# A change to a kernel

A Trainium2 kernel in raw Bass. Each change is traced through the code before it is run; then its result is given, and at the end why.

## The inputs

From the reference program:

~~~python
kernel_name = 'mk_xattn_ffn_d2_seqx_r8_f819a9'
~~~

The reference program's inputs, by name, type and shape:

~~~text
x: float32 [16, 128, 128]
ctx_1024: float32 [16, 77, 128]
fside_Bx16xSxS2_0: float32 [16, 16, 128, 77]
mask_Bx16xSxS2_bk0: bool [16, 16, 128, 77]
L0_xattn_Wq: float32 [1024, 128]
L0_xattn_Wk: float32 [1024, 128]
L0_xattn_Wv: float32 [1024, 128]
L0_xattn_Wo: float32 [128, 1024]
L0_xattn_bo: float32 [128]
L0_ffn_wqkv: float32 [2, 128, 1536]
L0_ffn_q_scale: float32 [2, 64]
L0_ffn_k_scale: float32 [2, 64]
L0_ffn_wo: float32 [2, 512, 128]
L0_ffn_ln_g: float32 [2, 128]
L0_ffn_ln_b: float32 [2, 128]
L0_ffn_w1: float32 [2, 128, 682]
L0_ffn_b1: float32 [2, 682]
L0_ffn_w2: float32 [2, 341, 128]
L0_ffn_b2: float32 [2, 128]
L1_xattn_Wq: float32 [128, 128]
L1_xattn_bq: float32 [128]
L1_xattn_Wk: float32 [128, 128]
L1_xattn_bk: float32 [128]
L1_xattn_Wv: float32 [128, 128]
L1_xattn_bv: float32 [128]
L1_xattn_Wo: float32 [128, 128]
L1_xattn_bo: float32 [128]
L1_ffn_clip_x: float32 [1]
L1_ffn_clip_down: float32 [1]
L1_ffn_w_gate: float32 [352, 128]
L1_ffn_w_up: float32 [352, 128]
L1_ffn_w_down: float32 [128, 352]
~~~

## The kernel

This version passes the check below. Parts that the changes do not touch are left out, as marked.

~~~python
from contextlib import ExitStack
import concourse.bass as bass
from concourse import mybir
ALU = mybir.AluOpType
ACT = mybir.ActivationFunctionType
AX = mybir.AxisListType
F32 = mybir.dt.float32
BF16 = mybir.dt.bfloat16
U8 = mybir.dt.uint8
MASKED = -1.0e30
LN_EPS = 1e-5
WINDOW = 64
# ... lines 13 to 15 left out
def need(eng, sem, value):
    if not isinstance(value, int) or value > 0:
        eng.wait_ge(sem, value)
# ... lines 19 to 26 left out
class Core:
    def __init__(self, nc, ctx, B, T, D, M):
        self.nc, self.sems, self.kept = nc, [], []
        self.B, self.T, self.D, self.M = B, T, D, M
# ... lines 31 to 36 left out
        self.half = self.sb(ctx, "half", [128, 32])
# ... lines 38 to 40 left out
        self.bank = [ctx.enter_context(nc.psum_tensor(f"bank{i}", [128, 512], F32)) for i in range(8)]
    def sb(self, ctx, name, shape, dt=F32):
        return ctx.enter_context(self.nc.sbuf_tensor(name, shape, dt))
    def sem(self, name):
        self.sems.append(self.nc.alloc_semaphore(name=name))
        return self.sems[-1]
# ... lines 47 to 58 left out
        self.core, self.ctx, self.name = core, ctx, name
# ... lines 60 to 71 left out
        D, T, DH = core.D, core.T, dram["cos"].shape[2]
# ... lines 73 to 87 left out
class FfnWeights(Weights):
    def __init__(self, core, ctx, dram, layer):
        super().__init__(core, ctx, f"c{layer}")
        D, T = core.D, core.T
# ... lines 92 to 94 left out
        self.sizes = [min(self.W, self.HID - c * self.W) for c in range(self.CH)]
# ... lines 96 to 101 left out
    def load(self, sp, dram):
# ... lines 103 to 107 left out
        for c, n in enumerate(self.sizes):
# ... lines 109 to 115 left out
        D = core.D
# ... lines 117 to 123 left out
class QuantisedWeights(Weights):
    QMAX = 127.0
    ROUND = 1.5 * 2.0 ** 23
    def __init__(self, core, ctx, dram):
        super().__init__(core, ctx, "e")
        D, I = core.D, dram["w_gate"].shape[0]
        self.CH = CH = -(-I // 128)
        self.sizes = [min(128, I - 128 * c) for c in range(CH)]
# ... lines 132 to 141 left out
    def fill(self, pool):
        for i in range(2):
            self.core.nc.gpsimd.memset(self.wgu[self.sizes[-1]:128, i, self.CH - 1, :], 1.0).then_inc(self.filled, 1)
            pool.wait_ge(self.filled, i + 1)
    def load(self, sp, dram):
# ... lines 147 to 149 left out
        for i, w in enumerate(("w_gate", "w_up")):
            for c, n in enumerate(self.sizes):
# ... lines 152 to 156 left out
    def quantise(self, dve, part):
        nc, CH, D = self.core.nc, self.CH, self.core.D
        rows = self.wgu[:, :, :, :].rearrange("i w c d -> i (w c) d")
        wd = self.wd[:, :]
        if part == 0:
# ... lines 162 to 164 left out
        if part == 1:
            nc.vector.tensor_reduce(self.top[:, 2 * CH:], wd, AX.X, ALU.max, apply_absolute_value=True).then_inc(self.steps, 1)
            dve.wait_ge(self.steps, 2)
            nc.vector.tensor_scalar(self.scale[:, :], self.top[:, :], 1.0 / self.QMAX, None, ALU.mult).then_inc(self.steps, 1)
            dve.wait_ge(self.steps, 3)
            nc.vector.reciprocal(self.inv[:, :], self.scale[:, :]).then_inc(self.steps, 1)
            nc.vector.tensor_scalar(self.diag[:, :], self.core.eye[:, :], self.scale[:, 2 * CH:], None,
                                    ALU.mult).then_inc(self.steps, 1)
        if part == 2:
            dve.wait_ge(self.steps, 5)
            nc.vector.tensor_tensor(rows, rows, self.inv[:, 0:2 * CH].unsqueeze(2).to_broadcast([128, 2 * CH, D]),
                                    ALU.mult).then_inc(self.steps, 1)
        if part == 3:
            nc.vector.tensor_scalar(wd, wd, self.inv[:, 2 * CH:], None, ALU.mult).then_inc(self.steps, 1)
        if part >= 4:
            op0, a, op1, b = ((ALU.max, -self.QMAX - 1.0, ALU.min, self.QMAX),
                              (ALU.add, self.ROUND, ALU.subtract, self.ROUND))[part // 2 - 2]
            tile = (rows, wd)[part % 2]
            dve.wait_ge(self.steps, part + 2)
# ... lines 184 to 193 left out
def cross_attention_0(core, dram, later):
    nc, B, T, D, M = core.nc, core.B, core.T, core.D, core.M
# ... lines 196 to 202 left out
    pj, ps, pt, po = core.bank[0:2], core.bank[2:4], core.bank[4:6], core.bank[6:8]
# ... lines 204 to 206 left out
    def sem(name):
        return core.sem("a_" + name)
# ... lines 209 to 254 left out
    out_full, x_made = sem("out_full"), sem("x_made")
# ... lines 256 to 258 left out
    KT1 = slice(G * M, G * M + M)
    ROW = slice(512 - D, 512)
    def heads(g):
        return slice(G * g, G * g + G)
# ... lines 263 to 268 left out
    with nc.Block() as block:
# ... lines 270 to 304 left out
        def _(pool):
            nc.gpsimd.memset(core.half[:, :], -0.5).then_inc(filled, 1)
# ... lines 307 to 311 left out
            def body(k, par, hk):
                for g in range(NG):
                    b, gg = next_group(k, g)
                    if has(b, B):
                        pool.wait_ge(p_inverse, b * NG + (gg + 1))
                        nc.gpsimd.tensor_tensor(p[:, gg, :, :], p[:, gg, :, :],
                                                rec[:, gg, :].unsqueeze(2).to_broadcast([T, G, M]),
                                                ALU.mult).then_inc(p_normed, 1)
                    b, gg, _, _ = ahead(k, par, hk, g)
                    if has(b, B):
                        pool.wait_ge(s_topped, b * NG + (gg + 1))
                        nc.gpsimd.tensor_tensor(p[:, gg, :, :], p[:, gg, :, :],
                                                top[:, gg, :].unsqueeze(2).to_broadcast([T, G, M]),
                                                ALU.subtract).then_inc(s_shifted, 1)
                    if g == 1 and has(k - 2, B):
                        pool.wait_ge(x_var, k - 1)
                        nc.gpsimd.tensor_tensor(rs1[:, :], ve1[:, :], core.half[:, 0:1], ALU.pow).then_inc(x_root, 1)
                    if isinstance(k, int) and k == 0:
                        four = slice(4 * g, 4 * g + 4)
                        pool.wait_ge(normed, B)
                        pool.wait_ge(wo_loaded, 32)
                        nc.gpsimd.tensor_tensor(x[:, four, :], x[:, four, :], bo[:, :].unsqueeze(1).to_broadcast([T, 4, D]),
                                                ALU.add).then_inc(bo_added, 1)
            sweep(pool, body, **STEPS)
        @block.scalar
        def _(act):
# ... lines 338 to 340 left out
            def body(k, par, hk):
                n, other = k + 1, 1 - par
                for g in range(NG):
# ... lines 344 to 347 left out
                    for i in range(2):
                        four = slice(4 * i, 4 * i + 4)
# ... lines 350 to 353 left out
                        if g == 1 and has(n, B):
                            act.wait_ge(k_full, n * 2 + (i + 1))
                            for r in range(2):
                                rows = slice(DK * r, DK * r + DK)
# ... lines 358 to 379 left out
        def _(dve):
# ... lines 381 to 383 left out
            def body(k, par, hk):
                n, other = k + 1, 1 - par
                for g in range(NG):
# ... lines 387 to 404 left out
                    if g == 1 and has(n, B):
                        dve.wait_ge(k1_full, n + 1)
                        nc.vector.tensor_scalar(core.kT1[:, n, :], ps[1][:, KT1], bk1[:, 0:1], None, ALU.add).then_inc(k1_out, 1)
                    if g == 2 and has(n, B):
                        dve.wait_ge(v1_full, n + 1)
                        nc.vector.tensor_tensor(core.v1[:, n, :], ps[0][0:M, ROW], bv1[:, :], ALU.add)
                    if g == 3 and isinstance(k, int) and k == 1:
                        dve.wait_ge(bo_added, B // 4)
                    if g == 3 and has(k - 1, B):
                        dve.wait_ge(out_full, k)
                        nc.vector.tensor_tensor(x[:, k - 1, :], x[:, k - 1, :], ps[1][:, ROW], ALU.add).then_inc(x_made, 1)
                    if has(b, B):
                        dve.wait_ge(unit_loaded[bp], hb * 48 + 48)
                        need(dve, p_turned, b * NG + (gg + 1 - NG))
                        nc.vector.tensor_tensor(p[:, gg, :, :], ps[gg % 2][:, 0:G * M].rearrange("t (h m) -> t h m", m=M),
                                                gate[:, bp, heads(gg), :], ALU.mult).then_inc(s_gated, 1)
                    b1, g1 = next_group(k, g)
                    if has(b1, B):
                        dve.wait_ge(p_made, b1 * NG + (g1 + 1))
                        nc.vector.tensor_reduce(total[:, g1, :], p[:, g1, :, :], AX.X, ALU.add).then_inc(p_summed, 1)
                    if g == 1 and has(k - 2, B):
                        dve.wait_ge(x_mean, k - 1)
                        nc.vector.tensor_scalar(ve1[:, :], mv1[:, 1:2], LN_EPS, None, ALU.add).then_inc(x_var, 1)
                    if has(b, B):
                        dve.wait_ge(s_gated, b * NG + (gg + 1))
                        nc.vector.scalar_tensor_tensor(p[:, gg, :, :], mask[:, bp, heads(gg), :], MASKED, p[:, gg, :, :],
                                                       ALU.mult, ALU.add).then_inc(s_masked, 1)
# ... lines 432 to 434 left out
                    if g == 2 and has(k - 2, B):
                        dve.wait_ge(x_root, k - 1)
                        nc.vector.tensor_scalar(y[:, k - 2, :], x[:, k - 2, :], mv1[:, 0:1], rs1[:, 0:1],
                                                ALU.subtract, ALU.mult).then_inc(y_made, 1)
# ... lines 439 to 446 left out
        def _(pe):
# ... lines 448 to 469 left out
            def body(k, par, hk):
                n, other = k + 1, 1 - par
                for g in range(NG):
# ... lines 473 to 489 left out
                    if g == 3 and has(k - 1, B):
# ... lines 491 to 495 left out
                        m.then_inc(out_full, 1)
# ... lines 497 to 531 left out
def norm_stream(core, name, y_into_x=False, arrived=None):
    nc, B, D = core.nc, core.B, core.D
# ... lines 534 to 537 left out
    def join(engine, i):
        four = slice(4 * i, 4 * i + 4)
        engine.tensor_tensor(x[:, four, :], x[:, four, :], y[:, four, :], ALU.add).then_inc(added, 1)
    def on_vector(dve, i):
        if i < FOURS:
# ... lines 543 to 556 left out
            nc.vector.tensor_scalar(mv[:, 4 * i:4 * i + 4, 1], mv[:, 4 * i:4 * i + 4, 1], LN_EPS, None,
                                    ALU.add).then_inc(varied, 1)
        if i:
            dve.wait_ge(rooted, i)
            for b in range(4 * i - 4, 4 * i):
                nc.vector.tensor_scalar(y[:, b, :], x[:, b, :], mv[:, b, 0:1], rs[:, b:b + 1],
                                        ALU.subtract, ALU.mult).then_inc(normed, 1)
    def on_pool(pool, i):
# ... lines 565 to 568 left out
        nc.gpsimd.tensor_tensor(rs[:, 4 * i:4 * i + 4], mv[:, 4 * i:4 * i + 4, 1], core.half[:, 0:4],
                                ALU.pow).then_inc(rooted, 1)
    return on_vector, on_pool, normed
def turn_stream(core, name, src, shifted, banks, made=None):
    nc, B, T, D = core.nc, core.B, core.T, core.D
    hT = core.hT
    turned, out = core.sem(name + "_turned"), core.sem(name + "_out")
    lo, hi = slice(0, D // 2), slice(D // 2, D)
# ... lines 577 to 585 left out
    def on_scalar(act, i):
        act.wait_ge(turned, i + 1)
        bank = banks[i][:, :].rearrange("d (b t) -> d b t", t=T)
        if shifted:
            nc.scalar.activation(hT[lo, 4 * i:4 * i + 4, :], bank[lo, :, :], ACT.Copy)
            nc.scalar.activation(hT[hi, 4 * i:4 * i + 4, 1:T], bank[hi, :, 0:T - 1], ACT.Copy).then_inc(out, 1)
        else:
            nc.scalar.activation(hT[:, 4 * i:4 * i + 4, :], bank, ACT.Copy).then_inc(out, 1)
    return on_tensor, on_scalar, out
def local_attention(core, weights, layer):
    nc, B, T, D = core.nc, core.B, core.T, core.D
# ... lines 597 to 603 left out
    b_oT, b_v, b_o, b_q, b_k, b_p = (core.bank[i] for i in (0, 1, 2, 3, 4, 7))
    b_s = core.bank[5:7]
# ... lines 606 to 608 left out
    def sem(name):
        return core.sem(f"b{layer}_{name}")
# ... lines 611 to 646 left out
    out_full, y_made = sem("out_full"), sem("y_made")
    STEPS = dict(first=-1, last=B + 1, steady=3, pairs=(B - 6) // 2)
    with nc.Block() as block:
        @block.gpsimd
        def _(pool):
# ... lines 652 to 656 left out
            def body(k, par, hk):
# ... lines 658 to 660 left out
                for i in range(2):
                    pool.wait_ge(qk_out, n * 2 + (i + 1))
                    need(pool, both_made, k * 2 + (i + 1))
                    for r in range(2):
                        at, of = slice(32 * r, 32 * r + 32), slice(32 - 32 * r, 64 - 32 * r)
                        m = nc.gpsimd.tensor_tensor(tmp[:, i, :, at], raw[:, other, i, :, of],
                                                    tb[:, i, at].unsqueeze(1).to_broadcast([T, H, 32]), ALU.mult)
                    m.then_inc(sin_made, 1)
                pool.wait_ge(bounded, n + 1)
                nc.gpsimd.tensor_tensor(ri[:, other, :, :], ss[:, other, :, :],
                                        core.half[:, 0:2 * H].rearrange("t (i h) -> t i h", i=2),
                                        ALU.pow).then_inc(rooted, 1)
                for i in range(2):
                    pool.wait_ge(both_made, n * 2 + (i + 1))
                    pool.wait_ge(rooted, n + 1)
                    nc.gpsimd.tensor_tensor(rot[:, other, i, :, :], rot[:, other, i, :, :],
                                            ri[:, other, i, :].unsqueeze(2).to_broadcast([T, H, DH]),
                                            ALU.mult).then_inc(rot_made, 1)
            sweep(pool, body, **STEPS)
        @block.scalar
        def _(act):
            act.wait_ge(filled, 3)
            turn_act(act, 0)
            def body(k, par, hk):
# ... lines 685 to 688 left out
                def raw_out(i):
                    bank, full = ((b_q, q_full), (b_k, k_full))[i]
# ... lines 691 to 693 left out
                    nc.scalar.activation(raw[:, other, i, :, :].rearrange("t h d -> t (h d)"), bank[:, :],
# ... lines 695 to 716 left out
                if has(k, B):
# ... lines 718 to 720 left out
                    for r in range(2):
                        rows = slice(64 * r, 64 * r + 64)
# ... lines 723 to 731 left out
        def _(dve):
            def stage(n, place):
                need(dve, v_full, n - 1)
                nc.vector.tensor_scalar(hs[:, place, :], hT[:, n, :], 1.0, None, ALU.mult).then_inc(h_staged, 1)
# ... lines 736 to 738 left out
            nc.vector.tensor_tensor(ta[:, :, :], cos[:, :, :], gain[:, :, :], ALU.mult).then_inc(tables, 1)
            for r in range(2):
                at, of = slice(32 * r, 32 * r + 32), slice(32 - 32 * r, 64 - 32 * r)
                nc.vector.tensor_tensor(tb[:, :, at], sin[:, :, at], gain[:, :, of], ALU.mult).then_inc(tables, 1)
# ... lines 743 to 746 left out
            def body(k, par, hk):
                n, other = k + 1, 1 - par
                def shifted(u, g):
# ... lines 750 to 754 left out
                    nc.vector.tensor_tensor(p[:, g, :, :], s, top[:, g, :].unsqueeze(2).to_broadcast([T, G, T]),
                                            ALU.subtract).then_inc(s_shifted, 1)
                def outputs(g):
# ... lines 758 to 763 left out
                    nc.vector.tensor_tensor(o[:, other, g * G:g * G + G, :], src[:, :, 0:DH],
                                            rec[:, g, :].unsqueeze(2).to_broadcast([T, G, DH]),
                                            ALU.mult).then_inc(o_out, 1)
                if has(k - 1, B):
                    shifted(k - 1, 1)
                if has(n, B):
                    for i in range(2):
                        dve.wait_ge(qk_out, n * 2 + (i + 1))
                        need(dve, q_turned if i == 0 else k_turned, k)
                        nc.vector.tensor_tensor(rot[:, other, i, :, :], raw[:, other, i, :, :],
                                                ta[:, i, :].unsqueeze(1).to_broadcast([T, H, DH]),
                                                ALU.mult).then_inc(cos_made, 1)
# ... lines 776 to 782 left out
                if has(n, B):
                    dve.wait_ge(squared, n + 1)
                    need(dve, rooted, n - 1)
                    nc.vector.tensor_reduce(ss[:, other, :, :], sq[:, :, :, :], AX.X, ALU.add).then_inc(summed, 1)
# ... lines 787 to 790 left out
                if has(n, B):
                    for i in range(2):
                        dve.wait_ge(cos_made, n * 2 + (i + 1))
                        dve.wait_ge(sin_made, n * 2 + (i + 1))
                        nc.vector.tensor_tensor(rot[:, other, i, :, :], rot[:, other, i, :, :], tmp[:, i, :, :],
                                                ALU.add).then_inc(both_made, 1)
                if has(k - 2, B):
                    dve.wait_ge(out_full, k - 1)
                    nc.vector.tensor_tensor(y[:, k - 2, :], y[:, k - 2, :], b_oT[:, 0:D], ALU.add).then_inc(y_made, 1)
# ... lines 800 to 805 left out
        def _(pe):
# ... lines 807 to 809 left out
            def body(k, par, hk):
                n, other = k + 1, 1 - par
                def project(i):
                    bank, out, was, full = ((b_q, qT_out, n - 1, q_full), (b_k, kz_out, k * 2, k_full),
                                            (b_v, v_out, n, v_full))[i]
                    need(pe, out, was)
                    nc.tensor.matmul(bank[:, :], hs[:, other, :], w[:, i * F:i * F + F]).then_inc(full, 1)
# ... lines 817 to 877 left out
                if has(k - 2, B):
# ... lines 879 to 881 left out
                    m.then_inc(out_full, 1)
# ... lines 883 to 889 left out
def local_ffn(core, weights, layer):
    nc, T, D = core.nc, core.T, core.D
# ... lines 892 to 894 left out
    HID, CH, W, sizes = weights.HID, weights.CH, weights.W, weights.sizes
# ... lines 896 to 898 left out
    b_sh, b_hT, b_g, b_a, b_out = core.bank[0], core.bank[1], core.bank[2:4], core.bank[4:6], core.bank[6]
# ... lines 900 to 902 left out
    def sem(name):
        return core.sem(f"c{layer}_{name}")
# ... lines 905 to 916 left out
    out_full, out_added, y_made = sem("out_full"), sem("out_added"), sem("y_made")
    STEPS = dict(first=-1, last=U + 1, steady=2, pairs=(U - 4) // 2)
    def chunk(bank, c):
        return bank[c // 2][0:sizes[c], c % 2 * N:c % 2 * N + N]
    with nc.Block() as block:
        @block.gpsimd
        def _(pool):
            def body(k, par, hk):
                n = k + 1
                if has(n, U):
                    pool.wait_ge(varied, n + 1)
                    nc.gpsimd.tensor_tensor(rs[:, :], mv[:, :, 1], core.half[:, 0:J], ALU.pow).then_inc(rooted, 1)
            sweep(pool, body, **STEPS)
        @block.scalar
        def _(act):
            weights.wait(act)
            def body(k, par, hk):
# ... lines 934 to 939 left out
                if has(k, U):
                    for c in range(CH):
# ... lines 942 to 944 left out
                        nc.scalar.activation(gl[0:sizes[c], c, :], chunk(b_g, c), ACT.Gelu,
                                             bias=b1g[0:sizes[c], c:c + 1]).then_inc(g_out, 1)
# ... lines 947 to 952 left out
        def _(dve):
            weights.wait(dve)
            def body(k, par, hk):
                n, other = k + 1, 1 - par
                if has(n, U):
                    need(dve, turned, k)
                    nc.vector.tensor_scalar(s[:, other, :, 0:D // 2], y[:, bass.ds(n * J, J), 0:D // 2], 1.0, None,
                                            ALU.mult).then_inc(low_made, 1)
# ... lines 961 to 972 left out
                    nc.vector.tensor_scalar(mv[:, :, 1], mv[:, :, 1], LN_EPS, None, ALU.add).then_inc(varied, 1)
                if has(k - 2, U):
                    dve.wait_ge(out_full, k - 1)
                    at = y[:, bass.ds((k - 2) * J, J), :]
                    nc.vector.tensor_tensor(at, at, b_out[:, 0:J * D].rearrange("t (j d) -> t j d", j=J),
                                            ALU.add).then_inc(out_added, 1)
                    dve.wait_ge(out_added, k - 1)
                    nc.vector.tensor_tensor(at, at, b2[:, :].unsqueeze(1).to_broadcast([T, J, D]), ALU.add).then_inc(y_made, 1)
                if has(n, U):
                    dve.wait_ge(rooted, n + 1)
                    for j in range(J):
                        m = nc.vector.tensor_scalar(s[:, other, j, :], s[:, other, j, :], mv[:, j, 0:1], rs[:, j:j + 1],
                                                    ALU.subtract, ALU.mult)
                    m.then_inc(normed, 1)
                if has(k, U):
                    for c in range(CH):
# ... lines 989 to 991 left out
                        if c == 0:
                            need(dve, out_full, k - 1)
                        nc.vector.scalar_tensor_tensor(hh[0:sizes[c], par, c, :], chunk(b_a, c), b1a[0:sizes[c], c:c + 1],
                                                       gl[0:sizes[c], c, :], ALU.add, ALU.mult).then_inc(h_made, 1)
            sweep(dve, body, **STEPS)
        @block.tensor
        def _(pe):
            weights.wait(pe)
            def narrow(j, place):
                for c in range(CH):
                    m = nc.tensor.matmul(b_out[:, j * D:j * D + D], hh[0:sizes[c], place, c, j * T:j * T + T],
                                         w2[0:sizes[c], c, :], start=(c == 0), stop=(c == CH - 1))
                return m
            def body(k, par, hk):
# ... lines 1006 to 1010 left out
                if has(k, U):
                    pe.wait_ge(hT_out, k + 1)
                    for bank, full, at, freed in ((b_g, g_full, HID, g_out), (b_a, a_full, 0, h_made)):
                        need(pe, freed, k * CH)
                        for c in range(CH):
                            m = nc.tensor.matmul(chunk(bank, c), w1[:, at + c * W:at + c * W + sizes[c]], hT[:, par, :])
# ... lines 1017 to 1028 left out
                if has(k - 1, U):
                    narrow(1, other).then_inc(out_full, 1)
            sweep(pe, body, **STEPS)
    core.end_stage(ctx)
def cross_attention_1(core, weights, last):
    nc, B, T, D, M = core.nc, core.B, core.T, core.D, core.M
# ... lines 1035 to 1038 left out
    b_q, b_s, b_pT, b_o, b_oT, b_out = core.bank[2:8]
# ... lines 1040 to 1042 left out
    def sem(name):
        return core.sem("d_" + name)
# ... lines 1045 to 1058 left out
    turn_pe, turn_act, hT_out = turn_stream(core, "d_h", y, False, [core.bank[0], core.bank[1]] * 2, normed)
# ... lines 1060 to 1064 left out
    out_full, x_made = sem("out_full"), sem("x_made")
    x_stats, x_mean, x_var, x_root, y_made = sem("x_stats"), sem("x_mean"), sem("x_var"), sem("x_root"), sem("y_made")
    STEPS = dict(first=-1, last=U + 2, steady=3, pairs=(U - 4) // 2)
    with nc.Block() as block:
        @block.gpsimd
        def _(pool):
            weights.wait(pool)
            for i in range(B // 4 + 1):
                if i < B // 4:
                    norm_pool(pool, i)
                if i:
                    four = slice(4 * i - 4, 4 * i)
                    pool.wait_ge(normed, 4 * i)
                    nc.gpsimd.tensor_tensor(x[:, four, :], x[:, four, :], bo[:, :].unsqueeze(1).to_broadcast([T, 4, D]),
                                            ALU.add).then_inc(bo_added, 1)
            def body(k, par, hk):
                if has(k - 3, U):
                    pool.wait_ge(x_var, k - 2)
                    nc.gpsimd.tensor_tensor(rs[:, :], mv[:, :, 1], core.half[:, 0:J], ALU.pow).then_inc(x_root, 1)
# ... lines 1084 to 1115 left out
        def _(dve):
            norm_dve(dve, 0)
            norm_dve(dve, 1)
            def body(k, par, hk):
                n, other = k + 1, 1 - par
                if has(k, U):
# ... lines 1122 to 1126 left out
                    nc.vector.tensor_scalar(low[:, :], top[:, :], -SCALE, None, ALU.mult).then_inc(s_low, 1)
# ... lines 1128 to 1136 left out
                if has(k - 3, U):
                    dve.wait_ge(x_stats, k - 2)
                    nc.vector.tensor_copy(seen[:, 1:2], eye[:, 0:1])
                    for j in range(J):
                        m = nc.vector.bn_aggr(mv[:, j, :], st[:, j, :])
                    m.then_inc(x_mean, 1)
                    dve.wait_ge(x_mean, k - 2)
                    nc.vector.tensor_scalar(mv[:, :, 1], mv[:, :, 1], LN_EPS, None, ALU.add).then_inc(x_var, 1)
                if has(k - 1, U):
                    dve.wait_ge(o_summed, k)
                    dve.wait_ge(o_full, k)
                    nc.vector.tensor_tensor(o[:, other, :, :], b_o[:, 0:J * D].rearrange("t (j d) -> t j d", d=D),
                                            rec[:, :].unsqueeze(2).to_broadcast([T, J, D]), ALU.mult).then_inc(o_out, 1)
                if isinstance(k, int) and k == 2:
                    dve.wait_ge(bo_added, B // 4)
                if has(k - 2, U):
                    dve.wait_ge(out_full, k - 1)
                    at = x[:, bass.ds((k - 2) * J, J), :]
                    nc.vector.tensor_tensor(at, at, b_out[:, 0:J * D].rearrange("t (j d) -> t j d", d=D),
                                            ALU.add).then_inc(x_made, 1)
                if has(k - 3, U):
                    dve.wait_ge(x_root, k - 2)
                    for j in range(J):
                        b = (k - 3) * J + j
                        m = nc.vector.tensor_scalar(y[:, b, :], x[:, b, :], mv[:, j, 0:1], rs[:, j:j + 1],
                                                    ALU.subtract, ALU.mult)
                    m.then_inc(y_made, 1)
                if isinstance(k, int) and k in (-1, 0, 1):
                    norm_dve(dve, k + 3)
            sweep(dve, body, **STEPS)
        @block.tensor
        def _(pe):
            turn_pe(pe, 0)
            pe.wait_ge(hT_out, 1)
            weights.wait(pe)
            def body(k, par, hk):
                n, other = k + 1, 1 - par
                if has(k - 1, U):
                    pe.wait_ge(p_made, k * J)
                    for j in range(J):
                        m = nc.tensor.transpose(b_pT[0:M, j * T:j * T + T], p[:, other, j, :], eye[:, :])
                    m.then_inc(p_turned, 1)
                if isinstance(k, int) and k == 1:
                    pe.wait_ge(hT_out, 2)
                if has(n, U):
                    need(pe, q_out, n)
                    nc.tensor.matmul(b_q[:, 0:J * T].rearrange("d (j t) -> d j t", t=T), wq[:, :],
                                     hT[:, bass.ds(n * J, J), :]).then_inc(q_full, 1)
                if has(k, U):
                    pe.wait_ge(q_out, k + 1)
                    need(pe, p_made, k * J)
                    for j in range(J):
                        m = nc.tensor.matmul(b_s[:, j * M:j * M + M], qT[:, par, j, :], core.kT1[:, k * J + j, :])
                    m.then_inc(s_full, 1)
                if has(k - 2, U):
                    pe.wait_ge(o_out, k - 1)
                    for j in range(J):
                        m = nc.tensor.transpose(b_oT[:, j * T:j * T + T], o[:, par, j, :], eye[:, :])
                    m.then_inc(o_turned, 1)
                if has(k - 1, U):
                    pe.wait_ge(pT_out, k)
                    need(pe, o_out, k - 1)
                    for j in range(J):
                        m = nc.tensor.matmul(b_o[:, j * D:j * D + D], pT[:, j, :], core.v1[:, (k - 1) * J + j, :])
                    m.then_inc(o_full, 1)
                if has(k - 2, U):
                    pe.wait_ge(oT_out, k - 1)
                    need(pe, x_made, k - 2)
                    for j in range(J):
                        m = nc.tensor.matmul(b_out[:, j * D:j * D + D], oT[:, j, :], wo[:, :])
                    m.then_inc(out_full, 1)
                if isinstance(k, int) and k in (0, 1, 2):
                    turn_pe(pe, k + 1)
                if isinstance(k, int) and k == 2:
                    pe.wait_ge(hT_out, B // 4)
            sweep(pe, body, **STEPS)
    core.end_stage(ctx)
def quantised_ffn(core, weights, out):
    nc, B, T, D = core.nc, core.B, core.T, core.D
    CH, sizes = weights.CH, weights.sizes
# ... lines 1217 to 1222 stand in the diff
    b_g, b_u, b_out = core.bank[2:4], core.bank[4:6], core.bank[6:8]
    ctx = ExitStack()
    def sb(name, shape, dt=F32):
        return core.sb(ctx, "e_" + name, shape, dt)
    def sem(name):
        return core.sem("e_" + name)
    wgu, wd, s_w, diag = weights.wgu, weights.wd, weights.scale, weights.diag
    sig, silu = weights.sigmoid, sb("silu", [128, 2])
    wguT = sb("wguT", [D, 2, CH, 128], BF16)
    wdT = sb("wdT", [128, CH, D], BF16)
    ones = sb("ones", [128, 128])
    s_d = sb("s_d", [T, D])
    near = sb("near", [128, 2])
    far = sb("far", [128, 2])
    s_a = sb("s_a", [128, 2])
    i_a = sb("i_a", [128, 2])
    s_gu = sb("s_gu", [128, 2 * CH])
    t0 = sb("t0", [D, B * T])
    xq = sb("xq", [D, B * T], BF16)
    sl = sb("sl", [128, 2, N])
    us = sb("us", [128, N])
    h = sb("h", [128, CH, B * T])
    near_h = sb("near_h", [128, CH * NT])
    hq = sb("hq", [128, CH, B * T], BF16)
    res = sb("res", [T, 2, PER, D])
    filled, w_turned, w_out = sem("filled"), sem("w_turned"), sem("w_out")
    turn_pe, turn_act, hT_out = turn_stream(core, "e_h", y, False, [core.bank[0], core.bank[1]] * 2)
    d_full = sem("d_full")
    a_near, a_far, a_steps = sem("a_near"), sem("a_far"), sem("a_steps")
    q_scaled, q_rounded, q_made = sem("q_scaled"), sem("q_rounded"), sem("q_made")
    g_full, u_full, g_out, u_out, h_near = sem("g_full"), sem("u_full"), sem("g_out"), sem("u_out"), sem("h_near")
    h_dve, h_pool = sem("h_dve"), sem("h_pool")
# ... lines 1255 to 1263 stand in the diff
    NP = CH * NT
    EVERY = 3
    def by_pool(n):
        return -(-n // EVERY)
# ... lines 1268 to 1282 stand in the diff
            pool.wait_ge(filled, 1)
            nc.gpsimd.memset(near_h[:, :], 0.0).then_inc(filled, 1)
            pool.wait_ge(filled, 2)
            pool.wait_ge(a_near, 1)
            nc.gpsimd.partition_all_reduce(far[:, 0:1], near[:, 0:1], 128, bass.bass_isa.ReduceOp.max).then_inc(a_far, 1)
            for i in range(0, NP, EVERY):
                c, rows, cols = piece(i)
                pool.wait_ge(g_out, i + 1)
                pool.wait_ge(u_out, by_pool(i + 1))
                nc.gpsimd.tensor_tensor(h[rows, c, cols], us[rows, :], sl[rows, i % 2, :], ALU.mult).then_inc(h_pool, 1)
            pool.wait_ge(a_near, 2)
            pool.wait_ge(a_far, 1)
            nc.gpsimd.partition_all_reduce(far[:, 1:2], near[:, 1:2], 128, bass.bass_isa.ReduceOp.max).then_inc(a_far, 1)
            for t in range(NT - 1):
                pool.wait_ge(out_scaled, t + 1)
                nc.gpsimd.tensor_tensor(res[:, t % 2, :, :], res[:, t % 2, :, :], x[:, PER * t:PER * t + PER, :],
                                        ALU.add).then_inc(out_made, 1)
        @block.scalar
        def _(act):
            nc.scalar.activation(silu[:, :], weights.sigmoid[:, :], ACT.Silu)
            for i in range(B // 4):
                turn_act(act, i)
            for i in range(3):
                act.wait_ge(w_turned, i + 1)
                if i < 2:
                    nc.scalar.activation(wguT[:, i, :, :].rearrange("d c i -> d (c i)"), b_w[i % 2][:, 0:CH * 128],
                                         ACT.Copy).then_inc(w_out, 1)
                else:
                    nc.scalar.activation(wdT[:, :, :].rearrange("i c d -> i (c d)"), b_w[0][:, 0:CH * D],
                                         ACT.Copy).then_inc(w_out, 1)
            for t in range(NT):
                act.wait_ge(q_rounded, t + 1)
                nc.scalar.activation(xq[:, t * N:t * N + N], t0[:, t * N:t * N + N], ACT.Copy,
                                     bias=-ROUND).then_inc(q_made, 1)
            for i in range(NP):
                c, rows, cols = piece(i)
                act.wait_ge(g_full, i + 1)
                need(act, h_pool, by_pool(i - 1))
                need(act, h_dve, i - 1 - by_pool(i - 1))
                nc.scalar.activation(sl[rows, i % 2, :], b_g[i % 2][rows, :], ACT.Silu, scale=s_gu[rows, c:c + 1]).then_inc(g_out, 1)
                if i % EVERY == 0:
                    act.wait_ge(u_full, i + 1)
                    need(act, h_pool, by_pool(i))
                    nc.scalar.activation(us[rows, :], b_u[i % 2][rows, :], ACT.Copy,
                                         scale=s_gu[rows, CH + c:CH + c + 1]).then_inc(u_out, 1)
            def over_scale(t):
                c, rows, cols = piece(CH * t + CH - 1)
                nc.scalar.activation(h[rows, c, cols], h[rows, c, cols], ACT.Copy, scale=i_a[rows, 1:2],
                                     bias=ROUND).then_inc(hq_act, 1)
            act.wait_ge(a_steps, 7)
            over_scale(0)
            for i in range(NP):
                c, rows, cols = piece(i)
                act.wait_ge(hq_rounded, i + 1)
                nc.scalar.activation(hq[rows, c, cols], h[rows, c, cols], ACT.Copy, bias=-ROUND).then_inc(hq_made, 1)
                if c == 0 and i + CH < NP:
                    over_scale(i // CH + 1)
        @block.vector
        def _(dve):
            nc.vector.tensor_reduce(near[:, 0:1], y[:, :, :].rearrange("t b d -> t (b d)"), AX.X, ALU.max,
                                    apply_absolute_value=True).then_inc(a_near, 1)
            dve.wait_ge(filled, 2)
            dve.wait_ge(a_far, 1)
            def scale_of(a, steps):
                nc.vector.scalar_tensor_tensor(s_a[:, a:a + 1], far[:, a:a + 1], 1.0 / QMAX, sig[:, a:a + 1],
                                               ALU.mult, ALU.mult).then_inc(a_steps, 1)
                dve.wait_ge(a_steps, steps + 1)
                nc.vector.reciprocal(i_a[:, a:a + 1], s_a[:, a:a + 1]).then_inc(a_steps, 1)
            def rounded(to, of, by, n, scaled, done):
                nc.vector.tensor_scalar(to, of, by, QMAX, ALU.mult, ALU.min).then_inc(scaled, 1)
                dve.wait_ge(scaled, n + 1)
                nc.vector.tensor_scalar(to, to, -QMAX - 1.0, ROUND, ALU.max, ALU.add).then_inc(done, 1)
            scale_of(0, 0)
            nc.vector.tensor_scalar(s_gu[:, :], s_w[:, 0:2 * CH], s_a[:, 0:1], None, ALU.mult).then_inc(a_steps, 1)
            dve.wait_ge(a_steps, 3)
            for t in range(NT):
                cols = slice(t * N, t * N + N)
                dve.wait_ge(hT_out, t + 1)
                rounded(t0[:, cols], hTf[:, cols], i_a[:, 0:1], t, q_scaled, q_rounded)
            def largest(i):
                c, rows, cols = piece(i)
                if i % EVERY == 0:
                    dve.wait_ge(h_pool, by_pool(i + 1))
                else:
                    dve.wait_ge(h_dve, i + 1 - by_pool(i + 1))
                nc.vector.tensor_reduce(near_h[rows, i:i + 1], h[rows, c, cols], AX.X, ALU.max,
                                        apply_absolute_value=True).then_inc(h_near, 1)
            for i in range(NP):
                if i % EVERY == 0:
                    continue
                c, rows, cols = piece(i)
                dve.wait_ge(u_full, i + 1)
                dve.wait_ge(g_out, i + 1)
                nc.vector.scalar_tensor_tensor(h[rows, c, cols], b_u[i % 2][rows, :], s_gu[rows, CH + c:CH + c + 1],
                                               sl[rows, i % 2, :], ALU.mult, ALU.mult).then_inc(h_dve, 1)
                if i % EVERY == EVERY - 1:
                    largest(i - EVERY + 1)
                largest(i)
            dve.wait_ge(h_near, NP)
            nc.vector.tensor_reduce(near[:, 1:2], near_h[:, :], AX.X, ALU.max).then_inc(a_near, 1)
            dve.wait_ge(a_far, 2)
            scale_of(1, 3)
            dve.wait_ge(d_full, 1)
            dve.wait_ge(a_steps, 5)
            nc.vector.tensor_scalar(s_d[:, :], b_out[1][:, 0:D], s_a[:, 1:2], None, ALU.mult).then_inc(a_steps, 2)
            dve.wait_ge(a_steps, 7)
            def scaled_out(t):
                dve.wait_ge(out_full, t + 1)
                need(dve, written[t % 2], 16 * (t // 2))
                bank = b_out[t % 2][:, :].rearrange("t (b d) -> t b d", d=D)
                nc.vector.tensor_tensor(res[:, t % 2, :, :], bank, s_d[:, :].unsqueeze(1).to_broadcast([T, PER, D]),
                                        ALU.mult).then_inc(out_scaled, 1)
            for i in range(NP):
                c, rows, cols = piece(i)
                if c < CH - 1:
                    rounded(h[rows, c, cols], h[rows, c, cols], i_a[rows, 1:2], i - i // CH, hq_scaled, hq_rounded)
                else:
                    dve.wait_ge(hq_act, i // CH + 1)
                    nc.vector.tensor_scalar(h[rows, c, cols], h[rows, c, cols], ROUND - QMAX - 1.0, ROUND + QMAX,
# ... lines 1402 to 1411 stand in the diff
                turn_pe(pe, i)
            pe.wait_ge(hT_out, B // 4)
            for i in range(2):
                for c in range(CH):
                    m = nc.tensor.transpose(b_w[i][:, c * 128:c * 128 + 128], wgu[:, i, c, :], eye[:, :])
                m.then_inc(w_turned, 1)
            pe.wait_ge(w_out, 1)
            for c in range(CH):
                m = nc.tensor.transpose(b_w[0][0:sizes[c], c * D:c * D + D], wd[:, 128 * c:128 * c + sizes[c]], eye[:, :])
            m.then_inc(w_turned, 1)
            pe.wait_ge(w_out, 2)
            pe.wait_ge(filled, 2)
            nc.tensor.matmul(b_out[1][:, 0:D], ones[:, :], diag[:, :]).then_inc(d_full, 1)
            pe.wait_ge(w_out, 3)
            for i in range(NP):
                c, rows, cols = piece(i)
                pe.wait_ge(q_made, i // CH + 1)
                last = i - 2
                need(pe, g_out, last + 1)
                if last >= 0 and last % EVERY == 0:
                    pe.wait_ge(u_out, by_pool(last + 1))
                elif last >= 0:
                    pe.wait_ge(h_dve, last + 1 - by_pool(last + 1))
                for bank, w, full in ((b_g, 0, g_full), (b_u, 1, u_full)):
                    nc.tensor.matmul(bank[i % 2][rows, :], wguT[:, w, c, rows], xq[:, cols]).then_inc(full, 1)
            pe.wait_ge(a_steps, 7)
            for t in range(NT):
                pe.wait_ge(hq_made, CH * (t + 1))
                need(pe, out_scaled, t - 1)
                for j in range(PER):
                    b = PER * t + j
# ... lines 1443 to 1448 stand in the diff
    B, T, D = dram["x"].shape
    M = dram["ctxT"].shape[2]
    with ExitStack() as ctx:
        core = Core(nc, ctx, B, T, D, M)
        later = LaterWeights(core, ctx, dram)
        cross_attention_0(core, dram, later)
        for layer, (attention, ffn) in enumerate(later.layers):
            local_attention(core, attention, layer)
            local_ffn(core, ffn, layer)
        cross_attention_1(core, later.second, later.quantised)
        quantised_ffn(core, later.quantised, out)
        nc.clear_and_free_semaphores(core.kept)
def layout(inputs):
    import numpy as np
    def arr(name):
        return np.asarray(inputs[name])
    B, T, D = arr("x").shape
    M = arr("ctx_1024").shape[1]
    H = arr("fside_Bx16xSxS2_0").shape[1]
    DH = arr("L0_ffn_q_scale").shape[1]
    f32 = np.float32
    place = np.arange(DH // 2, dtype=f32) * f32(2)
    token = np.arange(T, dtype=f32)
    turn = token[:, None] * (f32(1) / f32(10000) ** (place / f32(DH)))[None, :]
    base = (place + f32(0.4 * DH)) / f32(1.4 * DH)
    grow = base[None, :] ** ((token - f32(T // 2)) / f32(WINDOW // 2))[:, None]
    cos = np.stack([np.cos(turn) * grow * f32(QK_SCALE), np.cos(turn) / grow], axis=1)
    sin = np.stack([np.sin(turn) * grow * f32(QK_SCALE), np.sin(turn) / grow], axis=1)
    back = np.arange(T)[:, None] - np.arange(T)[None, :]
    return {
        "cos": np.concatenate([cos, cos], axis=-1).astype(f32),
        "sin": np.concatenate([-sin, sin], axis=-1).astype(f32),
        "far": np.where((back < 0) | (back > WINDOW), f32(MASKED), f32(0)),
        "down": np.eye(T, k=1, dtype=f32),
        "ln_g": arr("L0_ffn_ln_g"),
        "ln_b": arr("L0_ffn_ln_b"),
        "w1": arr("L0_ffn_w1"),
        "b1": arr("L0_ffn_b1"),
        "w2": arr("L0_ffn_w2"),
        "b2": arr("L0_ffn_b2"),
        "wqkv": arr("L0_ffn_wqkv"),
        "wo": arr("L0_ffn_wo"),
        "qk_gain": np.stack([arr("L0_ffn_q_scale"), arr("L0_ffn_k_scale")], axis=1),
        "x": arr("x"),
        "eye": np.eye(128, dtype=np.float32),
        "ctxT": arr("ctx_1024").transpose(0, 2, 1),
        "gate": arr("fside_Bx16xSxS2_0").transpose(0, 2, 1, 3),
        "mask": arr("mask_Bx16xSxS2_bk0").transpose(0, 2, 1, 3).reshape(B, T, H * M),
        "WqT0": arr("L0_xattn_Wq").T,
        "WkT0": arr("L0_xattn_Wk").T,
        "WvT0": arr("L0_xattn_Wv").T,
        "WoT0": arr("L0_xattn_Wo").T,
        "bo0": arr("L0_xattn_bo"),
        "Wq1": arr("L1_xattn_Wq"),
        "bq1": arr("L1_xattn_bq"),
        "Wo1": arr("L1_xattn_Wo"),
        "bo1": arr("L1_xattn_bo"),
        "clip_x": arr("L1_ffn_clip_x"),
        "clip_down": arr("L1_ffn_clip_down"),
        "w_gate": arr("L1_ffn_w_gate"),
        "w_up": arr("L1_ffn_w_up"),
        "w_down": arr("L1_ffn_w_down"),
        "Wk1": arr("L1_xattn_Wk"),
        "bk1": arr("L1_xattn_bk"),
        "Wv1": arr("L1_xattn_Wv"),
        "bv1": arr("L1_xattn_bv"),
    }
def kernel(**inputs):
    import numpy as np
    import concourse.bacc as bacc
    from concourse.bass_utils import run_bass_kernel_spmd
    nc = bacc.Bacc("TRN2", target_bir_lowering=False, num_devices=1)
    arrays = {f"in_{k}": np.ascontiguousarray(a) for k, a in layout(inputs).items()}
    dram = {k[3:]: nc.dram_tensor(k, a.shape, mybir.dt.from_np(a.dtype), kind="ExternalInput").ap()
            for k, a in arrays.items()}
    out = nc.dram_tensor("out", inputs["x"].shape, F32, kind="ExternalOutput").ap()
    program(nc, dram, out)
    result = run_bass_kernel_spmd(nc, [arrays], core_ids=[0])
    return result.results[0]["out"]
~~~

## The check

Each version is built for the chip and then run in the instruction-level simulator with its race detector on. The run must end, and the outputs must be finite and agree with the reference within bounds. A version can fail by a data race, a semaphore race, a deadlock, NaN or inf, wrong values, a read of memory that it has not written, or a refusal by the build. The simulator fills memory that was never written with NaN and refuses most reads of bytes that still belong to an earlier tile.

## Change 1, to the kernel above

~~~diff
--- before.py
+++ after.py
@@ -1217,6 +1217,7 @@
     NT = 4
     N = B * T // NT
     PER = B // NT
+    HALF = PER // 2
     QMAX, ROUND = weights.QMAX, weights.ROUND
     x, y, hT, eye = core.x, core.y, core.hT, core.eye
     b_w = core.bank[0:2]
@@ -1255,9 +1256,8 @@
     hq_scaled, hq_act, hq_rounded, hq_made = sem("hq_scaled"), sem("hq_act"), sem("hq_rounded"), sem("hq_made")
     last_made = sem("last_made")
     out_full, out_scaled, out_made = sem("out_full"), sem("out_scaled"), sem("out_made")
-    written = [sem("written0"), sem("written1")]
+    written, last_written = [sem("written0"), sem("written1")], sem("last_written")
     hTf = hT[:, :, :].rearrange("d b t -> d (b t)")
-    xf = x[:, :, :].rearrange("t b d -> t (b d)")
     def piece(i):
         t, c = divmod(i, CH)
         return c, slice(0, sizes[c]), slice(t * N, t * N + N)
@@ -1268,15 +1268,18 @@
     with nc.Block() as block:
         @block.sync
         def _(sp):
-            for t in range(NT):
-                if t < NT - 1:
-                    sp.wait_ge(out_made, t + 1)
-                else:
-                    sp.wait_ge(last_made, 1)
+            for t in range(NT - 1):
+                sp.wait_ge(out_made, t + 1)
                 sp.dma_start(out[PER * t:PER * t + PER, :, :].rearrange("b t d -> t b d"),
                              res[:, t % 2, :, :]).then_inc(written[t % 2], 16)
-            for w in written:
-                sp.wait_ge(w, 16 * NT // 2)
+            for half in range(2):
+                sp.wait_ge(last_made, half + 1)
+                b = PER * (NT - 1) + HALF * half
+                sp.dma_start(out[b:b + HALF, :, :].rearrange("b t d -> t b d"),
+                             res[:, (NT - 1) % 2, HALF * half:HALF * half + HALF, :]).then_inc(last_written, 16)
+            sp.wait_ge(written[0], 16 * (NT // 2))
+            sp.wait_ge(written[1], 16 * (NT // 2 - 1))
+            sp.wait_ge(last_written, 32)
         @block.gpsimd
         def _(pool):
             nc.gpsimd.memset(ones[:, :], 1.0).then_inc(filled, 1)
@@ -1402,10 +1405,19 @@
                                             ALU.max, ALU.min).then_inc(hq_rounded, 1)
                 if i % CH == CH - 1 and i > CH:
                     scaled_out(i // CH - 1)
-            scaled_out(NT - 1)
-            dve.wait_ge(out_scaled, NT)
-            nc.vector.tensor_tensor(res[:, (NT - 1) % 2, :, :], res[:, (NT - 1) % 2, :, :], x[:, PER * (NT - 1):, :],
-                                    ALU.add).then_inc(last_made, 1)
+            t = NT - 1
+            need(dve, written[t % 2], 16 * (t // 2))
+            for half in range(2):
+                part = slice(HALF * half, HALF * half + HALF)
+                dve.wait_ge(out_full, t + 1 + half)
+                nc.vector.tensor_tensor(res[:, t % 2, part, :],
+                                        b_out[t % 2][:, :].rearrange("t (b d) -> t b d", d=D)[:, part, :],
+                                        s_d[:, :].unsqueeze(1).to_broadcast([T, HALF, D]),
+                                        ALU.mult).then_inc(out_scaled, 1)
+                dve.wait_ge(out_scaled, t + 1 + half)
+                nc.vector.tensor_tensor(res[:, t % 2, part, :], res[:, t % 2, part, :],
+                                        x[:, PER * t + HALF * half:PER * t + HALF * half + HALF, :],
+                                        ALU.add).then_inc(last_made, 1)
         @block.tensor
         def _(pe):
             for i in range(B // 4):
@@ -1443,6 +1455,8 @@
                     for c in range(CH):
                         m = nc.tensor.matmul(b_out[t % 2][:, j * D:j * D + D], hq[0:sizes[c], c, b * T:b * T + T],
                                              wdT[0:sizes[c], c, :], start=(c == 0), stop=(c == CH - 1))
+                    if t == NT - 1 and j == HALF - 1:
+                        m.then_inc(out_full, 1)
                 m.then_inc(out_full, 1)
     core.end_stage(ctx)
 def program(nc, dram, out):
~~~

### Trace

1. The diff, hunk by hunk.
 - Hunk 1 adds `HALF = PER // 2`.
 - Hunk 2 adds the semaphore `last_written` and drops the view `xf`.
 - Hunk 3 (sync queue): three stores for t = 0..2 on `written[t % 2]`, then two half stores of `res[:, 1, ...]` gated by `last_made` 1 and 2, counted on `last_written`; new final waits.
 - Hunk 4 (vector queue): `scaled_out(NT - 1)` and the final add become two halves over `b_out[1]` (bank 7), `res[:, 1, part, :]`, `s_d`, `x`, with `out_full`, `out_scaled`, `last_made`.
 - Hunk 5 (tensor queue): an extra `out_full` increment at t = 3, j = HALF - 1.

2. Sizes. `bank[i]` is 128 x 512 F32, one 2 KiB bank. `turn_stream` views a full bank as `"d (b t) -> d b t"` four batches at a time, so 4T = 512 and T = 128. Its bank list `[core.bank[0], core.bank[1]] * 2` has four entries for `range(B // 4)`, so B = 16. Then N = 512, PER = 4, HALF = 2. The view `"t (b d) -> t b d"` of a whole bank against PER batches gives D = 128. Slices are `part` = 0:2 and 2:4, which are bank columns 0:256 and 256:512.

3. Is `xf` still used? The printed rest of `quantised_ffn` reads `x[:, PER * t:...]` and `hTf`, never `xf`. The removal is clean. `HALF` is defined before every use.

4. Do the sync waits add up? `written[0]` gets t = 0 and t = 2, total 32; the wait is `16 * (NT // 2)` = 32. `written[1]` gets only t = 1, total 16; the wait is `16 * (NT // 2 - 1)` = 16. `last_written` gets two increments of 16, and the only wait is 32. The Trainium skill's DMA page warns that two DMAs in flight on one semaphore make an intermediate value ambiguous. Only the full sum is awaited here, so that warning does not bite.
 Half 0 stores `out[12:14]` from `res[:, 1, 0:2, :]`, half 1 stores `out[14:16]` from `res[:, 1, 2:4, :]`. With t = 0..2 covering 0:12, all 16 batches are written once.

5. Is `res[:, 1]` free when the vector engine overwrites it? `need(dve, written[t % 2], 16 * (t // 2))` at t = 3 is `written[1] >= 16`, the store of t = 1. That store followed `out_made >= 2`, so Pool's add on that slot had finished as well. Both halves come after this wait on the vector queue, so it closes for both.

6. Read after write on the vector engine. Half 0 multiplies into `res[:, 1, 0:2, :]`, increments `out_scaled`, then waits for `t + 1 + half` = 4 before the add. Earlier increments of `out_scaled` are t = 0, 1, 2, total 3, so 4 means exactly this multiply. Half 1 takes it to 5 and waits for 5. The multiply of half 1 touches columns disjoint from the add and store of half 0. Pool waits only for 1, 2, 3, which these do not disturb. `last_made` goes 1, 2, matching the sync queue.

7. Operands. The multiply takes one tensor from PSUM (`b_out[1]`) and one from SBUF (`s_d` broadcast); F32 throughout. The add is SBUF only. `x` slices are 12:14 and 14:16. All legal. `s_d` was awaited by `a_steps >= 7` before `scaled_out`.

8. `out_full` counts. PE, t = 0, 1, 2: one increment each after j = 3, values 1, 2, 3. At t = 3, j = 1 (`t == NT - 1 and j == HALF - 1`) raises it to 4 on the last `c` matmul of j = 1; after the loop the j = 3 matmul raises it to 5. The vector engine waits for `t + 1 + half` = 4 and 5. `scaled_out(0..2)` wait for 1, 2, 3. The counts agree and no wait starves. PE at t = 3 has `need(pe, out_scaled, t - 1)` = 2, set by `scaled_out(1)`, so the previous user of bank 7 has been drained.

9. What happens on bank 7 between `out_full` = 4 and 5? PE at t = 3 runs `nc.tensor.matmul(b_out[t % 2][:, j * D:j * D + D], ...)` for j = 0, 1, 2, 3, all in `b_out[1]`, that is bank 7. After the increment at j = 1 there is no wait in the tensor queue: the loop goes straight to j = 2, writing columns 256:384, then j = 3, columns 384:512. `hq_made >= CH * 4` was awaited before the j loop, so nothing stalls PE in between.
 On the other side, once `out_full` is 4 the vector engine runs its multiply with `b_out[t % 2][:, :]...[:, part, :]`, reading columns 0:256 of the same bank 7 over all T = 128 partitions, every quadrant.

10. Could the disjoint columns make that safe? By bytes they are disjoint: 0:256 is read, 256:512 is written. The Trainium skill's PSUM page says a TensorE write and a VectorE read of one bank and quadrant at the same time collide even at disjoint columns, with an error raised and wrong data for the reader; its rule is to guard by bank, not by address. The outputs cover all four quadrants on both sides, so no quadrant separation helps.

11. Is there any order that closes it? The vector read needs only `out_full >= 4`. PE's j = 2 and j = 3 matmuls wait for nothing from the vector engine after that point; `out_scaled` 4 is never awaited by PE. The only later edge is PE to vector at 5, which protects half 1 alone. If the vector engine is late, for example waiting on `written[1]`, the accesses may not overlap in time, yet nothing orders them.

12. Accumulation bits. `start=(c == 0)` at j = 2 clears the bits of the whole bank, but the groups j = 0 and j = 1 ended with `stop` before it, and the skill says only bits, not data, are cleared. Values for j = 0, 1 would stand apart from the collision.

13. Does the earlier code ever read one half of a bank under PE writes? Before this change each `b_out` bank was handed over by one `out_full` after all four j. The gate and up matmuls alternate `bank[i % 2]` with waits on the users of piece i - 2. The printed loops of `cross_attention_1` also put the increment after the last j. So the half-bank handover is new with this change.

14. Weighing. Counts, slot reuse, DMA waits and operands close in steps 3 to 8. The remaining fault is the unordered pair on bank 7: the VectorE read of half 0 against the TensorE writes of j = 2 and j = 3. The likely result is a PSUM bank conflict reported as a race. The residual doubt is whether the detector compares banks or only bytes, since by bytes nothing overlaps.

Verdict before the run: it fails with a data race (chance of passing: 16 in 100).

### Result

The version failed with a data race.

~~~text
PsumBankConflict: PSUM bank conflict (core 0): DVE READ(bank7) and the earlier PE WRITE(bank7) both use PSUM bank 7, partitions 0-31, and nothing orders them: the earlier instruction is PE instruction #3018 and engine DVE is only synchronized with PE instructions through #3012.
Prior Instruction I-7334 :  PE Matmult out=[dt.float32@bank7_set+384:[[512, 128], [1, 128]]] in=[dt.bfloat16@e_wdT_set+256:[[384, 96], [1, 128]], dt.bfloat16@e_hq_set+6016:[[6144, 96], [1, 128]]] start_tensor_calc=False stop_tensor_calc=True tile_size=(128, 128) tile_position=(0, 0)  update:S[e_out_full]++1
Current Instruction I-7182 : DVE TensorTensor wait:S[e_out_full]>=4 out=[dt.float32@e_res_set+512:[[1024, 128], [1, 256]]] in=[dt.float32@bank7_set:[[512, 128], [1, 256]], dt.float32@e_s_d_set:[[128, 128], [0, 2], [1, 128]]] op=AluOpType.mult  update:S[e_out_scaled]++1
~~~

## Trying a fix

Steps 9 to 11 found it: DVE I-7182, released by `e_out_full` at 4 (PE #3012), reads bank 7 unordered with PE #3018, the last matmul at j = 3. The second half needs its own idle bank; `b_w[0]` is free after `w_out` reaches 3.

~~~diff
--- before.py
+++ after.py
@@ -1412,5 +1412,5 @@
                 dve.wait_ge(out_full, t + 1 + half)
                 nc.vector.tensor_tensor(res[:, t % 2, part, :],
-                                        b_out[t % 2][:, :].rearrange("t (b d) -> t b d", d=D)[:, part, :],
+                                        (b_out[t % 2], b_w[0])[half][:, :].rearrange("t (b d) -> t b d", d=D)[:, part, :],
                                         s_d[:, :].unsqueeze(1).to_broadcast([T, HALF, D]),
                                         ALU.mult).then_inc(out_scaled, 1)
@@ -1454,5 +1454,6 @@
                     b = PER * t + j
                     for c in range(CH):
-                        m = nc.tensor.matmul(b_out[t % 2][:, j * D:j * D + D], hq[0:sizes[c], c, b * T:b * T + T],
+                        bank = b_w[0] if t == NT - 1 and j >= HALF else b_out[t % 2]
+                        m = nc.tensor.matmul(bank[:, j * D:j * D + D], hq[0:sizes[c], c, b * T:b * T + T],
                                              wdT[0:sizes[c], c, :], start=(c == 0), stop=(c == CH - 1))
                     if t == NT - 1 and j == HALF - 1:
~~~

At t = 3 the matmuls for j = 2 and 3 now write bank 0, so bank 7 is only read after `out_full` reaches 4; half 1 reads bank 0 after 5. The new risk is an earlier user of bank 0: its transposes are PE's own, and ScalarE's copies out of it are covered by PE's wait for `w_out` 3. No count changes, and the column ranges stay the same, so a second hidden fault seems unlikely. Chance of passing: 94 in 100.

The patched version passed the check.

The run confirms that no conflict is left once half 1 has bank 0; the patched version was not run on a chip. The patch cures the fault: no access is merely delayed, and the multiply of half 0 may still run beside the matmuls of j = 2 and j = 3. No part of the change is given up, and `b_w[0]` was already allocated. The printed code shows no second place to mend.

## Why change 1 failed

The rule that decides the case is in the message and in the Trainium skill's PSUM page: accesses of two engines are to be ordered by bank and quadrant, even for disjoint columns. Before the change, the `out_full` increment came only after the last j, so the vector engine read a result bank of this loop when PE had finished with it. A chip would be harmed too whenever the accesses overlap: the skill gives an error and, mostly, wrong data for the reader.

The trace in hindsight. Steps 9 to 11 decided it, and they hold: no wait between j = 1 and j = 3, a vector read of the same bank, and no edge back to PE. Recounting the semaphore values, slices and slots of steps 4 to 8 gives the same numbers, and 6016 = 2 x 2048 + 15 x 128 agrees with B = 16 and T = 128 of step 2. Step 13's "the half-bank handover is new with this change" rests partly on left-out lines of the other stages. The result settles the doubt of step 14: the check compares banks and partitions, since the two named accesses share no column. The patched version leaves the counts of step 8 as they were.

To carry over. When a PSUM result is released in parts by an earlier semaphore increment, check whether TensorE still writes that same bank afterwards in a quadrant that the reader uses; disjoint columns do not help, and the rest needs another bank, another quadrant or an ordering wait.
